# A change to a kernel

A Trainium2 kernel in raw Bass. Each change is traced through the code before it is run; then its result is given, and at the end why.

## The inputs

From the reference program:

~~~python
kernel_name = 'mk_prb_d1_jaxref_r4_4aa810'
~~~

The reference program's inputs, by name, type and shape:

~~~text
L0_attn_hidden_states: float32 [4, 1024, 512]
L0_attn_Wq: float32 [512, 2048]
L0_attn_bq: float32 [2048]
L0_attn_Wcmp: float32 [512, 1]
L0_attn_bcmp: float32 [1]
L0_attn_Wk: float32 [512, 128]
L0_attn_bk: float32 [128]
L0_attn_Wv: float32 [512, 128]
L0_attn_bv: float32 [128]
L0_attn_Wlk: float32 [512, 2048]
L0_attn_blk: float32 [2048]
L0_attn_Wlv: float32 [512, 2048]
L0_attn_blv: float32 [2048]
L0_attn_qn_w: float32 [128]
L0_attn_kn_w: float32 [128]
L0_attn_Wo: float32 [2048, 512]
L0_attn_bo: float32 [512]
L0_ffn_input2: float32 [512, 512]
L0_ffn_scale: float32 []
L0_ffn_scale1: float32 []
~~~

## The kernel

This version passes the check below. Parts that the changes do not touch are left out, as marked.

~~~python
from contextlib import ExitStack
import concourse.bass as bass
from concourse import mybir
F32 = mybir.dt.float32
F32R = mybir.dt.float32r
BF16 = mybir.dt.bfloat16
F8 = mybir.dt.float8e4
ALU = mybir.AluOpType
ACT = mybir.ActivationFunctionType
NB, SEQ, HID, NH, D = 4, 1024, 512, 16, 128
NT = SEQ // 128
KT = HID // 128
NG = NH // 2
NU = NB * NG * NT
NTT = NB * NT
NEG = -1e30
GONE = -3e38
BIG = 3.4e38
RMS_EPS = 128 * 1e-6
# ... lines 20 to 34 stand in the diff
def slots_of(u):
    s = u % 3
# ... lines 37 to 44 left out
    return ([0] if u % 8 == 0 else [0, 1]) + ([2] if u % 8 < 4 else [2, 3])
def unit_at(s, lag):
# ... lines 47 to 67 stand in the diff
def ffn_at(s, lag):
    for t in range(NTT):
        if ffn_base(t) + lag == s:
# ... lines 71 to 80 stand in the diff
    return out
CHUNKS = weight_chunks()
# ... lines 83 to 85 left out
def w_index(gi, c):
    return gi * 6 + c
def o_index(gi, c):
    return gi * 2 + c
def build(nc, x, Wq, bq, Wcmp, bcmp, Wk, bk, Wv, bv, Wlk, blk, Wlv, blv, qnw, knw, Wo, bo,
          W2, sc0, sc1, consts, tabs, ctabs, out):
    ctx = ExitStack()
    def sb(name, shape, dt=F32):
        return ctx.enter_context(nc.sbuf_tensor(name, shape, dt))
    def ps(name, shape):
        return ctx.enter_context(nc.psum_tensor(name, shape, F32))
    with ctx:
        S = {name: ctx.enter_context(nc.semaphore("s_" + name)) for name in SIGNALS}
        xh = sb("xh", [128, NT, KT, 128], F32R)
# ... lines 100 to 106 stand in the diff
        woh = sb("woh", [128, 2, 512], F32R)
        wol = sb("wol", [128, 2, 512], F32R)
        acc = sb("acc", [128, NT, 512])
# ... lines 110 to 112 left out
        qkl = sb("qkl", [128, 3, 2, 2, 128], F32R)
        v_ = sb("v", [128, 4, 2, 128])
# ... lines 115 to 122 stand in the diff
        P = sb("P", [128, 2, 2, 512])
# ... lines 124 to 129 left out
        ckl = sb("ckl", [128, 2, 256], F32R)
# ... lines 131 to 138 stand in the diff
        w2q = sb("w2q", [128, KT, 512], BF16)
        et = sb("et", [128, KT, 128])
        wkv = sb("wkv", [128, KT, 256])
# ... lines 142 to 144 left out
        wcb = sb("wcb", [128, 512])
# ... lines 146 to 163 stand in the diff
        ngr = sb("ngr", [128, 4, 2])
# ... lines 165 to 171 left out
        isc = sb("isc", [128, 5])
        bcm = sb("bcm", [128, 1])
        wrow = P[:, 1, 0, 0:256]
        bQK = ps("bQK", [128, 512])
        bVC = ps("bVC", [128, 512])
        bT = ps("bT", [128, 512])
        bS = [ps("bS0", [128, 512]), ps("bS1", [128, 512])]
        bP = [ps("bP0", [128, 512]), ps("bP1", [128, 512])]
        bY = ps("bY", [128, 512])
        ident = cst[:, C_ID:C_ID + 128]
        def flat(ap):
            return ap.rearrange("p a b c -> p (a b c)")
        def pair(ap):
# ... lines 185 to 190 stand in the diff
            a = C_MK + (0 if u % 3 == 0 or u % 8 == 0 else 128)
            return cst[:, a:a + nloc(u)]
        def w_parts(q):
            _, gi, c, _ = CHUNKS[q]
            w, src = gi % 2, wr[:, q % 2, :]
            if c < 4:
                return wh[:, w, c, 0:512], wl[:, w, c, 0:512], src
            k0 = 2 * (c - 4)
# ... lines 199 to 209 stand in the diff
                if q >= 2:
                    k2, g2, c2, _ = CHUNKS[q - 2]
                    if k2 == "o":
                        e.wait_ge(S["wolo"], o_index(g2, c2) + 1)
                    else:
                        e.wait_ge(S["split"], w_index(g2, c2) + 1)
                dst, landed = wr[:, q % 2, :], S["d_w%d" % (q % 2)]
                if kind == "o":
                    h = 2 * g + c
                    e.dma_start(dst, Wo[h * 128:(h + 1) * 128, :]).then_inc(landed, 16)
                elif c < 4:
                    d4 = dst.rearrange("p (h k d) -> p h k d", h=2, k=2)
                    for j, w in enumerate((Wq, Wlk)):
                        src = w[c * 128:(c + 1) * 128, g * 256:(g + 1) * 256].rearrange("p (h d) -> p h d", h=2)
                        e.dma_start(d4[:, :, j, :], src).then_inc(landed, 16)
                else:
                    k0 = 2 * (c - 4)
                    src = Wlv[k0 * 128:(k0 + 2) * 128, g * 256:(g + 1) * 256].rearrange("(k p) n -> p k n", p=128)
                    e.dma_start(dst.rearrange("p (k n) -> p k n", k=2), src).then_inc(landed, 16)
            def load_bias(gi):
                g = gi % NG
                if gi >= 2:
                    e.wait_ge(S["raw"], 8 * (gi - 1))
                for j, w in enumerate((bq, blk)):
                    for h in range(2):
                        o = g * 256 + h * 128
                        src = w[o:o + 128].rearrange("(a d) -> a d", a=1).broadcast_to([128, 128])
                        e.dma_start(br[:, gi % 2, h, j, :], src).then_inc(S["d_b%d" % (gi % 2)], 16)
            def load_acc(t):
                i = t % 8
                if t < 8:
                    e.dma_start(acc[:, i, :], x[0, i * 128:(i + 1) * 128, :]).then_inc(S["d_a%d" % i], 16)
                    return
                e.wait_ge(S["d_is"], 16 * (t - 7))
# ... lines 244 to 261 stand in the diff
                e.dma_start(xs[t, 1], pair(f32(xsl[:, :, :]))).then_inc(S["d_xs"], 16)
            def fetch_x(t):
# ... lines 264 to 266 left out
                e.wait_ge(S["d_xs"], 32 * (t - 7))
                e.dma_start(pair(f32(xh[:, t % 8])), xs[t, 0]).then_inc(S["d_r%d" % (t % 8)], 16)
                e.dma_start(pair(f32(xl[:, t % 8])), xs[t, 1]).then_inc(S["d_r%d" % (t % 8)], 16)
            def store(u):
                b, i = u // 64, u % 8
                if b == 0:
                    e.wait_ge(S["bo0"], i + 1)
# ... lines 274 to 303 stand in the diff
                if tile_at(s, "park") is not None and tile_at(s, "park") >= 8:
                    park_x(tile_at(s, "park"))
                if s >= NU and s < NU + 2:
# ... lines 307 to 309 left out
                if u8 is not None and (u8 // 8) % 8 == 7 and u8 + 8 < NU:
                    load_acc(u8 // 64 * 8 + 8 + u8 % 8)
                if u2 is not None and (u2 // 8) % 8 == 7 and u2 + 8 < NU:
                    fetch_x(u2 // 64 * 8 + 8 + u2 % 8)
                while qnext < len(CHUNKS) and CHUNKS[qnext][3] <= s + 1:
                    load_chunk(qnext)
# ... lines 316 to 332 stand in the diff
                e.wait_ge(S["d_o%d" % i], 16 * NB)
        def run_tensor(e):
# ... lines 335 to 340 left out
            def proj_qk(u, half):
                gi, i, w = u // 8, u % 8, u // 8 % 2
# ... lines 343 to 356 left out
            def proj_v(u):
                gi, i, w = u // 8, u % 8, u // 8 % 2
# ... lines 359 to 438 left out
            def turn_x(t):
# ... lines 440 to 449 left out
                e.matmul(bY[:, 0:128], onef[:, :], dg[:, :], start=True, stop=True).then_inc(S["bc"], 1)
                free["Y"] = ("eg", t + 1)
            def entries(t):
                e.wait_ge(S["wm"], t + 1)
                e.wait_ge(S[free["Y"][0]], free["Y"][1])
                for kt in range(KT):
                    last = e.matmul(bY[:, kt * 32:(kt + 1) * 32], xt[:, t % XR, kt * 128:(kt + 1) * 128], wm[:, :],
                                    start=True, stop=True)
                last.then_inc(S["et"], 1)
                free["Y"] = ("put_et", t + 1)
            def ckv(k):
# ... lines 461 to 467 stand in the diff
                free["Y"] = ("css", k + 1)
            def turn_ck(k):
                e.wait_ge(S["cks"], k + 1)
                e.wait_ge(S[free["T"][0]], free["T"][1])
                e.transpose(bT[:, 0:128], ckr[:, 0:128], ident).then_inc(S["ct"], 1)
                free["T"] = ("lo_ck", k + 1)
            def ffn(t):
                e.wait_ge(S["q8"], 4 + ffn_pos(t) + 1)
# ... lines 476 to 481 left out
            def blv_out(g):
                e.wait_ge(S["wolo"], o_index(g, 1) + 1)
                e.wait_ge(S[free["Y"][0]], free["Y"][1])
                if g == 0:
                    e.wait_ge(S["bl"], 1)
                for h in range(2):
                    a, al = (w[:, 2 * g + h:2 * g + h + 1].broadcast_to([128, 128]) for w in (blh, bll))
                    e.matmul(bY[:, :], a, woh[:, h, :], start=h == 0, stop=False)
                    e.matmul(bY[:, :], a, wol[:, h, :], start=False, stop=False)
                    last = e.matmul(bY[:, :], al, woh[:, h, :], start=False, stop=h == 1)
                last.then_inc(S["bw"], 1)
                free["Y"] = ("bo2", g + 1)
            e.wait_ge(S["d_c"], 16 * 5)
            for s in range(FIRST, LAST):
                u0, u1, u2, u3, u4 = (unit_at(s, lag) for lag in range(5))
                if u0 is not None:
# ... lines 498 to 510 stand in the diff
                if u0 is not None:
# ... lines 512 to 516 left out
                    turn_p(u3, 1)
# ... lines 518 to 525 stand in the diff
                    entries(tile_at(s, "et"))
                if tile_at(s, "turn") is not None:
                    turn_x(tile_at(s, "turn"))
        def run_scalar(e):
# ... lines 530 to 543 left out
            def squares(u):
# ... lines 545 to 547 left out
                for k in range(4):
                    last = e.activation(junk[:, k, :], raw[:, u % 2, k // 2, k % 2, :], ACT.Square,
                                        accum_out=ss[:, u % 4, k:k + 1])
# ... lines 551 to 558 left out
            def exp_l(u, h):
                pl = P[:, u % 2, h, 0:nloc(u)]
                e.wait_ge(S["nm"], 2 * u + h + 1)
                e.activation(pl, pl, ACT.Exp, scale=r4[:, u % 4, 2 * h:2 * h + 1], bias=nm[:, u % 4, h, 1:2],
                             accum_out=su[:, u % 4, h, 1:2]).then_inc(S["el"], 1)
            def exp_s(u, h):
# ... lines 565 to 568 left out
                e.activation(es[:, h, 0:C], bS[h][:, 256:256 + C], ACT.Exp, scale=r4[:, u % 4, 2 * h:2 * h + 1],
                             bias=nm[:, u % 4, h, 0:1]).then_inc(S["es"], 1)
# ... lines 571 to 580 left out
            def hi_wo(q):
                gi, c = CHUNKS[q][1:3]
                e.wait_ge(S["d_w%d" % (q % 2)], 16 * LANDED[q])
                if gi >= 1:
                    e.wait_ge(S["wo"], 8 * gi)
                e.activation(woh[:, c, :], wr[:, q % 2, :], ACT.Copy).then_inc(S["wohi"], 1)
            def hi_x(t):
                e.wait_ge(S["xt"], t + 1)
                if t >= 9:
                    e.wait_ge(S["d_xs"], 32 * (t - 8))
                dst = xh[:, t] if t < 8 else xsh[:, :, :]
# ... lines 592 to 613 stand in the diff
                    e.wait_ge(S["kv"], t // 4)
                e.activation(et[:, :, (t % 4) * 32:(t % 4 + 1) * 32], bY[:, 0:128].rearrange("p (k c) -> p k c", k=KT),
                             ACT.Copy).then_inc(S["put_et"], 1)
            def put_kv(k):
                b = k // 2
                e.wait_ge(S["kv"], k + 1)
# ... lines 620 to 637 left out
            for s in range(FIRST, LAST):
                u0, u1, u2, u3, u4 = (unit_at(s, lag) for lag in range(5))
# ... lines 640 to 661 left out
                if tile_at(s, "hi") is not None:
                    hi_x(tile_at(s, "hi"))
                if tile_at(s, "et") is not None:
                    put_et(tile_at(s, "et"))
                if tile_at(s, "hi") is not None:
                    cast_x(tile_at(s, "hi"))
                if u1 is not None:
                    put_v(u1)
                if tile_at(s, "ew") is not None:
                    exp_w(tile_at(s, "ew"))
                if block_at(s, "hi") is not None:
# ... lines 673 to 680 stand in the diff
                if u % 8 == 0:
# ... lines 682 to 684 left out
                e.tensor_tensor(flat(raw[:, u % 2]), bQK[:, :], flat(br[:, u // 8 % 2]), ALU.add).then_inc(S["raw"], 1)
            def rope_a(u):
                e.wait_ge(S["raw"], u + 1)
                if u >= 1:
                    e.wait_ge(S["add"], u)
# ... lines 690 to 696 stand in the diff
                if u == 0:
                    e.wait_ge(S["tab"], 1)
                e.tensor_tensor(kr, kr, wqk[:, :].unsqueeze(1).broadcast_to([128, 2, 64]),
                                ALU.mult).then_inc(S["krest"], 1)
            def eps_qk(u):
                e.wait_ge(S["sq"], u + 1)
                e.tensor_scalar(ss[:, u % 4], ss[:, u % 4], RMS_EPS, None, ALU.add, ALU.bypass).then_inc(S["veps"], 1)
            def rope_add(u):
                e.wait_ge(S["t1"], u + 1)
# ... lines 706 to 716 left out
            def mask_cmp(u, h):
                d_ = bS[h][:, 256 + width(u) - 32:256 + width(u)]
# ... lines 719 to 745 left out
            def pick(u, h):
# ... lines 747 to 750 left out
                e.scalar_tensor_tensor(out=P[:, u % 2, h, 256:256 + C], in0=rp[:, h, 0:C], scalar=GONE,
                                       in1=es[:, h, 0:C], op0=ALU.is_equal, op1=ALU.mult,
                                       accum_out=su[:, u % 4, h, 0:1]).then_inc(S["stt"], 1)
# ... lines 754 to 757 left out
            def inverse(u):
# ... lines 759 to 762 left out
                e.reciprocal(rs[:, u % 4], (su if u % 8 else rs)[:, u % 4]).then_inc(S["rs"], 1)
            def lo_c(u):
                e.wait_ge(S["hi_c"], u + 1)
                e.tensor_tensor(pair(cl[:, u % 2]), bVC[:, 256:512], f32(pair(ch[:, u % 2])),
                                ALU.subtract).then_inc(S["lo_c"], 1)
            def add_out(u):
                a = acc[:, u % 8, :]
                e.wait_ge(S["wo"], u + 1)
# ... lines 771 to 777 stand in the diff
                    e.wait_ge(S["init"], ffn_pos(u % 8) + 1)
                e.tensor_tensor(a, bY[:, :], a, ALU.add).then_inc(S["acc"], 1)
            def lo_wo(q):
                gi, c = CHUNKS[q][1:3]
# ... lines 782 to 811 stand in the diff
                if t >= 9:
                    e.wait_ge(S["d_xs"], 32 * (t - 8))
# ... lines 814 to 831 stand in the diff
                e.tensor_scalar(qb[:, :], b, 120.0, -120.0, ALU.min, ALU.max).then_inc(S["qb"], 1)
                e.wait_ge(S["qb"], n + 1)
                e.tensor_tensor(qb[:, :], b, qb[:, :], ALU.subtract).then_inc(S["qd"], 1)
            def rejoin(n):
                dst = w2q[:, n, :] if n < KT else q8[:, (n - KT) % QR, :]
                e.wait_ge(S["qd"], n + 1)
                if n >= KT + QR:
                    e.wait_ge(S["ff"], n - KT - QR + 1)
                e.scalar_tensor_tensor(out=dst, in0=qb[:, :], scalar=2.0, in1=qa[:, :], op0=ALU.mult,
# ... lines 841 to 862 stand in the diff
                e.scalar_tensor_tensor(out=a, in0=bY[:, :], scalar=isc[:, 4:5], in1=a, op0=ALU.mult,
                                       op1=ALU.add).then_inc(S["init"], 1)
            def rope_ck(k):
                e.wait_ge(S["css"], k + 1)
                e.tensor_scalar(sm[:, 13:14], sm[:, 12:13], RMS_EPS, None, ALU.add, ALU.bypass).then_inc(S["cke"], 1)
# ... lines 868 to 871 left out
                e.tensor_tensor(ct[:, 1, 32:64], ckr[:, 0:32], cB[:, k % 2, 32:64], ALU.mult).then_inc(S["cm"], 1)
                e.tensor_tensor(ckr[:, 64:128], ckr[:, 64:128], wqk[:, :], ALU.mult).then_inc(S["crest"], 1)
                e.wait_ge(S["cm"], k + 1)
                e.tensor_tensor(ckr[:, 0:64], ct[:, 0, :], ct[:, 1, :], ALU.add).then_inc(S["cadd"], 1)
# ... lines 876 to 878 left out
                e.tensor_scalar(ckr[:, 0:128], ckr[:, 0:128], sm[:, 14:15], None, ALU.mult,
                                ALU.bypass).then_inc(S["cks"], 1)
            def lo_ck(k):
                b, c = k // 2, slice((k % 2) * 128, (k % 2 + 1) * 128)
                e.wait_ge(S["hi_ck"], k + 1)
                e.tensor_tensor(ckl[:, b % 2, c], bT[:, 0:128], f32(ckh[:, b % 2, c]),
# ... lines 885 to 900 stand in the diff
                for k in range(2):
                    d_, s_ = slice(32 * k, 32 * k + 32), slice(32 - 32 * k, 64 - 32 * k)
                    e.tensor_tensor(cB[:, :, d_], cB[:, :, d_], w[:, s_].unsqueeze(1).broadcast_to([128, 2, 32]),
                                    ALU.mult)
                e.tensor_tensor(wqk[:, :], wrow[:, 64:128], wrow[:, 192:256], ALU.mult).then_inc(S["tab"], 1)
            def bias_row(g):
                e.wait_ge(S["bw"], g + 1)
                if g:
                    e.wait_ge(S["bo2"], g)
                e.tensor_tensor(bob[:, :], bob[:, :], bY[:, :], ALU.add).then_inc(S["bo2"], 1)
            e.wait_ge(S["d_c"], 16 * 5)
# ... lines 912 to 914 left out
            e.tensor_tensor(isc[:, 4:5], sm[:, 14:15], sm[:, 15:16], ALU.mult).then_inc(S["isc"], 1)
            for s in range(FIRST, LAST):
                u0, u1, u2, u3, u4 = (unit_at(s, lag) for lag in range(5))
# ... lines 918 to 924 left out
                if tile_at(s, "stats") is not None:
                    norm_stats(tile_at(s, "stats"))
# ... lines 927 to 930 left out
                if tile_at(s, "lo") is not None:
# ... lines 932 to 937 stand in the diff
                    max8(u2, 0)
                    mask_max(u2, 1)
                    neg_max(u2, 0)
# ... lines 941 to 948 stand in the diff
                    init(ffn_at(s, 3), s)
                if u4 is not None:
                    lo_c(u4)
# ... lines 952 to 959 left out
                if u1 is not None:
# ... lines 961 to 968 stand in the diff
                    if c[0] == "o" and c[3] == s:
# ... lines 970 to 976 left out
                if ffn_at(s, 0) is not None:
# ... lines 978 to 987 stand in the diff
                    e.tensor_scalar(blT[:, :], blT[:, :], 0.5, None, ALU.mult, ALU.bypass).then_inc(S["blh"], 1)
# ... lines 989 to 991 left out
                    e.tensor_tensor(bll[:, :], blT[:, :], f32(blh[:, :]), ALU.subtract).then_inc(S["bl"], 1)
        def run_gpsimd(e):
            def power_qk(u):
# ... lines 995 to 997 left out
                    e.wait_ge(S["el"], 2 * (u - 4) + 2)
# ... lines 999 to 1005 stand in the diff
            def normalise_p(u, h):
# ... lines 1007 to 1015 left out
                e.tensor_scalar(pc, pc, rs[:, u % 4, h, 0:1], 0.5, ALU.mult, ALU.mult).then_inc(S["norm"], 1)
            def rope_b(u):
                e.wait_ge(S["raw"], u + 1)
                if u >= 1:
                    e.wait_ge(S["add"], u)
                else:
                    e.wait_ge(S["tab"], 1)
# ... lines 1023 to 1029 stand in the diff
                h_, l_, src = w_parts(q)
                e.wait_ge(S["d_w%d" % (q % 2)], 16 * LANDED[q])
                if gi >= 2:
                    e.wait_ge(S["qk"], 8 * (gi - 1))
                    e.wait_ge(S["v"], 8 * (gi - 1))
                e.tensor_scalar(h_, src, 1.0, 1.0, ALU.mult, ALU.mult).then_inc(S["sh"], 1)
                e.wait_ge(S["sh"], w_index(gi, c) + 1)
                e.tensor_tensor(l_, src, f32(h_), ALU.subtract).then_inc(S["split"], 1)
# ... lines 1038 to 1045 left out
            def quant_nan(n):
                dst = w2q[:, n, :] if n < KT else q8[:, (n - KT) % QR, :]
                e.wait_ge(S["qs"], n + 1)
                if n:
                    e.wait_ge(S["q8"], n)
                e.tensor_scalar(qn[:, :], dst, BIG / 450.0, 0.0, ALU.mult, ALU.mult).then_inc(S["qn"], 1)
                e.wait_ge(S["qn"], n + 1)
                e.tensor_tensor(dst, dst, qn[:, :], ALU.add).then_inc(S["q8"], 1)
            e.memset(onef[:, :], 1.0)
            e.memset(mh[:, :], -0.5).then_inc(S["ones"], 1)
            e.wait_ge(S["ones"], 1)
            for s in range(FIRST, LAST):
                u0, u2 = unit_at(s, 0), unit_at(s, 2)
                if u0 is not None:
# ... lines 1060 to 1067 stand in the diff
                    if c[0] == "w" and c[3] == s:
                        split(q)
                if tile_at(s, "power") is not None:
                    power_x(tile_at(s, "power"))
# ... lines 1072 to 1136 left out
~~~

## The check

Each version is built for the chip and then run in the instruction-level simulator with its race detector on. The run must end, and the outputs must be finite and agree with the reference within bounds. A version can fail by a data race, a semaphore race, a deadlock, NaN or inf, wrong values, a read of memory that it has not written, or a refusal by the build. The simulator fills memory that was never written with NaN and refuses most reads of bytes that still belong to an earlier tile. The race detector takes semaphore waits and drains, with what follows from them, as order. Queue order serves between TensorE's matmuls and transposes, except in the row-tile case below; on another engine it does not order a compute instruction's write after an earlier compute instruction's read, whatever the distance. It also counts as data races, when nothing orders them, two engines on one PSUM bank and 32-partition quadrant, reads included; two matmuls from different row tiles of one tiling mode into one bank and quadrant; and two Pool instructions in which different Q7 cores both read or both write the same 16 partitions, the cores being counted from each operand's start partition. A wait on an engine's compute instruction covers its earlier compute instructions. Most reads of SBUF or PSUM bytes last written under another tensor's name are refused, padding included.

## Change 1, to the kernel above

~~~diff
--- before.py
+++ after.py
@@ -20,15 +20,15 @@
 SQD = float(D) ** 0.5
 XR, QR = 2, 2
 C_ID, C_MK, C_MG, C_SEL, C_M32, C_N = 0, 128, 512, 640, 672, 704
-AHEAD = 8
-FIRST, LAST = -9, NU + 5
+AHEAD = 6
+FIRST, LAST = -AHEAD, NU + 5
 SIGNALS = (
     "tr qk v s pt c wo xt bc et kv ct ff bw "
     "kscale hi_qk p sq el es put_v hi_c wohi hi_x b8 ew put_et css hi_ck c8 "
     "lo_qk stt rs raw t1 krest veps add ngr mc m8 ttr mr nm lo_c acc wolo bs ba xv xn wl wlb dg lo_x "
     "eg neg re wtok wm init cke cm crest cadd cks lo_ck blh bl bo2 rsc isc wk tab rs0 "
     "r4 rstd ckp norm t2 sh split bo bo0 ones qb qd qs qn q8 "
-    "d_c d_2 d_3 d_t d_x0 d_x1 d_w0 d_w1 d_b0 d_b1 d_xs d_i d_is "
+    "d_c d_3 d_t d_w0 d_w1 d_b0 d_b1 d_xs d_i0 d_i1 d_is "
     "d_r0 d_r1 d_r2 d_r3 d_r4 d_r5 d_r6 d_r7 "
     "d_a0 d_a1 d_a2 d_a3 d_a4 d_a5 d_a6 d_a7 d_o0 d_o1 d_o2 d_o3 d_o4 d_o5 d_o6 d_o7"
 ).split()
@@ -47,21 +47,21 @@
     return s - lag if 0 <= s - lag < NU else None
 def tile_base(t):
     return t - AHEAD if t < 8 else 64 * (t // 8 - 1) + 5 + 7 * (t % 8)
-LAGS = {"load": (-1, -1), "power": (0, 0), "stats": (1, 0), "norm": (1, 1), "turn": (1, 1), "hi": (1, 1),
-        "max": (2, 2), "ew": (1, 2), "lo": (2, 2), "wm": (2, 3), "et": (2, 3), "park": (0, 3)}
-BLOCK_LAGS = {"kv": (3, 4), "put": (2, 3), "rope": (4, 5), "turn": (5, 6), "hi": (4, 5), "lo": (5, 6)}
+LAGS = {"stats": 0, "power": 0, "norm": 1, "turn": 1, "hi": 1, "max": 2, "ew": 2, "lo": 2, "wm": 3, "et": 3,
+        "park": 3}
+BLOCK_LAGS = {"kv": 4, "put": 3, "rope": 4, "turn": 5, "hi": 4, "lo": 5}
 def tile_at(s, stage):
     for t in range(NTT):
-        if tile_base(t) + LAGS[stage][t >= 8] == s:
+        if tile_base(t) + LAGS[stage] == s:
             return t
     return None
 def block_at(s, stage):
     for k in range(NTT // 4):
-        if tile_base(4 * k + 3) + BLOCK_LAGS[stage][k >= 2] == s:
+        if tile_base(4 * k + 3) + BLOCK_LAGS[stage] == s:
             return k
     return None
 def ffn_base(t):
-    return 4 + 7 * t if t < 8 else tile_base(t) + 2
+    return 10 + 7 * t if t < 8 else tile_base(t) + 2
 FFN_ORDER = sorted(range(NTT), key=ffn_base)
 def ffn_pos(t):
     return FFN_ORDER.index(t)
@@ -71,10 +71,10 @@
             return t
     return None
 def weight_chunks():
-    out = []
-    for s in range(-8, NU):
+    out = [("w", 0, c, c // 2 - AHEAD) for c in range(6)]
+    for s in range(NU):
         gi, i = s // 8, s % 8
-        if i == 3 and gi >= 0:
+        if i == 3:
             out += [("o", gi, 0, s), ("o", gi, 1, s)]
         if i != 3 and i != 7 and gi + 1 < NU // 8:
             out.append(("w", gi + 1, i if i < 3 else i - 1, s))
@@ -100,7 +100,7 @@
         xl = sb("xl", [128, NT, KT, 128], F32R)
         xsh = sb("xsh", [128, KT, 128], F32R)
         xsl = sb("xsl", [128, KT, 128], F32R)
-        ini = sb("ini", [128, 512])
+        ini = sb("ini", [128, 2, 512])
         wr = sb("wr", [128, 2, 512])
         wh = sb("wh", [128, 2, KT, 768], F32R)
         wl = sb("wl", [128, 2, KT, 768], F32R)
@@ -115,8 +115,8 @@
         raw = sb("raw", [128, 2, 2, 2, 128])
         t1 = sb("t1", [128, 2, 2, 64])
         t2 = sb("t2", [128, 2, 2, 64])
-        tA = sb("tA", [128, NT, 2, 64])
-        tB = sb("tB", [128, NT, 2, 64])
+        tA = sb("tA", [128, 2, NT, 64])
+        tB = sb("tB", [128, 2, NT, 64])
         cA = sb("cA", [128, 2, 64])
         cB = sb("cB", [128, 2, 64])
         wqk = sb("wqk", [128, 64])
@@ -131,8 +131,8 @@
         cv = sb("cv", [128, 2, 2, 128])
         xt = sb("xt", [128, XR, 512])
         q8 = sb("q8", [128, QR, 512], BF16)
-        a8 = sb("a8", [128, NT, 512], F8)
-        b8 = sb("b8", [128, NT, 512], F8)
+        a8 = sb("a8", [128, NT + 1, 512], F8)
+        b8 = sb("b8", [128, NT + 1, 512], F8)
         qa = sb("qa", [128, 512], BF16)
         qb = sb("qb", [128, 512], BF16)
         qn = sb("qn", [128, 512], BF16)
@@ -146,18 +146,17 @@
         bob = sb("bob", [128, 512])
         br = sb("br", [128, 2, 2, 2, 128])
         cst = sb("cst", [128, C_N])
-        a8w = sb("a8w", [128, 512], F8)
-        b8w = sb("b8w", [128, 512], F8)
         onef = sb("onef", [128, 128])
         junk = sb("junk", [128, 5, 128], BF16)
         xs = nc.dram_tensor("xs", (NTT, 2, 128, 512), F32, kind="Internal").ap()
         inis = nc.dram_tensor("inis", (NTT, 128, 512), F32, kind="Internal").ap()
         junkd = sb("junkd", [128, 512], BF16)
         dg = sb("dg", [128, 128])
-        eg = sb("eg", [128, 128])
+        eg = sb("eg", [128, 2, 128])
         wm = sb("wm", [128, 32])
         sm = sb("sm", [128, 16])
-        st = sb("st", [128, 12])
+        smt = sb("smt", [128, 2, 12])
+        st = sb("st", [128, 2, 12])
         mh = sb("mh", [128, 4])
         ss = sb("ss", [128, 4, 4])
         r4 = sb("r4", [128, 4, 4])
@@ -185,6 +184,15 @@
             return ap.rearrange("p a b -> p (a b)")
         def f32(ap):
             return ap.bitcast(F32)
+        def rows(t):
+            return acc[:, t, :] if t < 8 else ini[:, t % 2, :]
+        def rows_loaded(e, t):
+            if t < 8:
+                e.wait_ge(S["d_a%d" % t], 16)
+            else:
+                e.wait_ge(S["d_i%d" % (t % 2)], 16 * ((t - 8) // 2 + 3))
+        def slot8(t):
+            return min(t, NT)
         def bc(ap, n):
             return ap.rearrange("(a n) -> a n", a=1).broadcast_to([128, n])
         def mask_of(u):
@@ -199,11 +207,6 @@
             return (wh[:, w, k0:k0 + 2, 512:768], wl[:, w, k0:k0 + 2, 512:768],
                     src.rearrange("p (k n) -> p k n", k=2))
         def run_sync(e):
-            def load_x(t):
-                if t >= XR:
-                    e.wait_ge(S["et"], t - XR + 1)
-                e.dma_start(xt[:, t % XR, :], x[t // 8, (t % 8) * 128:(t % 8 + 1) * 128, :]).then_inc(
-                    S["d_x%d" % (t % XR)], 16)
             def load_chunk(q):
                 kind, gi, c, _ = CHUNKS[q]
                 g = gi % NG
@@ -244,18 +247,19 @@
                 e.wait_ge(S["d_o%d" % i], 16 * (t // 8))
                 e.dma_start(acc[:, i, :], inis[t]).then_inc(S["d_a%d" % i], 16)
             def load_w2(kt):
-                if kt:
-                    e.wait_ge(S["c8"], kt)
-                e.dma_start(ini[:, :], W2[kt * 128:(kt + 1) * 128, :]).then_inc(S["d_2"], 16)
+                if kt >= 2:
+                    e.wait_ge(S["c8"], kt - 1)
+                e.dma_start(ini[:, kt % 2, :], W2[kt * 128:(kt + 1) * 128, :]).then_inc(S["d_i%d" % (kt % 2)], 16)
             def load_ini(t):
-                if t == 8:
+                if t < 10:
                     e.wait_ge(S["c8"], KT)
                 else:
-                    e.wait_ge(S["d_is"], 16 * (t - 8))
-                e.dma_start(ini[:, :], x[t // 8, (t % 8) * 128:(t % 8 + 1) * 128, :]).then_inc(S["d_i"], 16)
+                    e.wait_ge(S["d_is"], 16 * (t - 9))
+                e.dma_start(ini[:, t % 2, :], x[t // 8, (t % 8) * 128:(t % 8 + 1) * 128, :]).then_inc(
+                    S["d_i%d" % (t % 2)], 16)
             def park_ini(t):
                 e.wait_ge(S["init"], ffn_pos(t) + 1)
-                e.dma_start(inis[t], ini[:, :]).then_inc(S["d_is"], 16)
+                e.dma_start(inis[t], ini[:, t % 2, :]).then_inc(S["d_is"], 16)
             def park_x(t):
                 e.wait_ge(S["lo_x"], t + 1)
                 e.dma_start(xs[t, 0], pair(f32(xsh[:, :, :]))).then_inc(S["d_xs"], 16)
@@ -274,30 +278,40 @@
                 else:
                     e.wait_ge(S["acc"], u + 1)
                 e.dma_start(out[b, i * 128:(i + 1) * 128, :], acc[:, i, :]).then_inc(S["d_o%d" % i], 16)
+            load_acc(0)
             e.dma_start(cst[:, :], consts).then_inc(S["d_c"], 16)
-            load_x(0)
-            e.dma_start(wcb[:, :], Wcmp.rearrange("n a -> a n").broadcast_to([128, 512])).then_inc(S["d_c"], 16)
-            e.dma_start(bcm[:, :], bc(bcmp, 1)).then_inc(S["d_c"], 16)
             e.dma_start(isc[:, 0:1], bc(sc0, 1)).then_inc(S["d_c"], 16)
             e.dma_start(isc[:, 1:2], bc(sc1, 1)).then_inc(S["d_c"], 16)
             load_chunk(0)
-            load_x(1)
-            e.dma_start(wrow[:, 0:128], bc(qnw, 128)).then_inc(S["d_t"], 16)
-            e.dma_start(wrow[:, 128:256], bc(knw, 128)).then_inc(S["d_t"], 16)
-            for j in range(2):
-                e.dma_start(tA[:, :, j, :], tabs[0]).then_inc(S["d_t"], 16)
-                e.dma_start(tB[:, :, j, :], tabs[1]).then_inc(S["d_t"], 16)
-            e.dma_start(cA[:, :, :], ctabs[0]).then_inc(S["d_t"], 16)
-            e.dma_start(cB[:, :, :], ctabs[1]).then_inc(S["d_t"], 16)
+            e.dma_start(wcb[:, :], Wcmp.rearrange("n a -> a n").broadcast_to([128, 512])).then_inc(S["d_c"], 16)
+            e.dma_start(bcm[:, :], bc(bcmp, 1)).then_inc(S["d_c"], 16)
+            load_acc(1)
+            load_chunk(1)
+            load_acc(2)
+            load_acc(3)
             e.dma_start(wkv[:, :, 0:128], Wk.rearrange("(k p) n -> p k n", p=128)).then_inc(S["d_t"], 16)
             e.dma_start(wkv[:, :, 128:256], Wv.rearrange("(k p) n -> p k n", p=128)).then_inc(S["d_t"], 16)
             e.dma_start(bkv[:, 0:128], bk.rearrange("(a n) -> a n", a=1)).then_inc(S["d_t"], 16)
             e.dma_start(bkv[:, 128:256], bv.rearrange("(a n) -> a n", a=1)).then_inc(S["d_t"], 16)
+            load_chunk(2)
+            load_acc(4)
+            load_chunk(3)
+            e.dma_start(wrow[:, 0:128], bc(qnw, 128)).then_inc(S["d_t"], 16)
+            e.dma_start(wrow[:, 128:256], bc(knw, 128)).then_inc(S["d_t"], 16)
+            e.dma_start(tA[:, 1], tabs[0]).then_inc(S["d_t"], 16)
+            e.dma_start(tB[:, 1], tabs[1]).then_inc(S["d_t"], 16)
+            e.dma_start(cA[:, :, :], ctabs[0]).then_inc(S["d_t"], 16)
+            e.dma_start(cB[:, :, :], ctabs[1]).then_inc(S["d_t"], 16)
+            load_chunk(4)
+            load_acc(5)
+            load_chunk(5)
+            load_bias(0)
+            load_acc(6)
+            load_acc(7)
             e.dma_start(bob[:, :], bc(bo, 512)).then_inc(S["d_3"], 16)
             e.dma_start(blT[:, :], blv.rearrange("(h d) -> d h", d=128),
                         allow_slow_non_contiguous=True).then_inc(S["d_3"], 16)
-            load_bias(0)
-            qnext = 1
+            qnext = 6
             for s in range(FIRST, LAST):
                 u6, u2 = unit_at(s, 4 if s >= NU else 6), unit_at(s, 2)
                 u8 = unit_at(s, 8)
@@ -316,17 +330,12 @@
                     qnext += 1
                 if s % 8 == 6 and 0 < s // 8 + 1 < NU // 8:
                     load_bias(s // 8 + 1)
-                t = tile_at(s, "load")
-                if t is not None and t >= 2:
-                    load_x(t)
-                if -2 <= s < 2:
-                    load_w2(s + 2)
-                if -5 <= s < 3:
-                    load_acc(s + 5)
+                if 0 <= s < KT:
+                    load_w2(s)
                 t = ffn_at(s, 5)
                 if t is not None and t >= 8:
                     park_ini(t)
-                t = ffn_at(s, 0)
+                t = tile_at(s + 1, "stats")
                 if t is not None and t >= 8:
                     load_ini(t)
             for i in range(NT):
@@ -461,7 +470,7 @@
                 e.wait_ge(S["put_et"], 4 * k + 4)
                 e.wait_ge(S[free["Y"][0]], free["Y"][1])
                 if k == 0:
-                    e.wait_ge(S["d_t"], 16 * 12)
+                    e.wait_ge(S["d_t"], 16 * 10)
                 for kt in range(KT):
                     e.matmul(bY[:, 0:256], et[:, kt, :], wkv[:, kt, :], start=kt == 0, stop=False)
                 e.matmul(bY[:, 0:256], onef[0:1, :], bkv[:, :], start=False, stop=True).then_inc(S["kv"], 1)
@@ -498,13 +507,15 @@
                     proj_qk(u0, 0)
                 if block_at(s, "kv") is not None:
                     ckv(block_at(s, "kv"))
+                if block_at(s, "turn") is not None:
+                    turn_ck(block_at(s, "turn"))
+                if 0 <= s < 64 and s % 8 == 5:
+                    blv_out(s // 8)
                 if u2 is not None:
                     scores(u2, 0)
                     scores(u2, 1)
                 if ffn_at(s, 3) is not None:
                     ffn(ffn_at(s, 3))
-                if block_at(s, "turn") is not None:
-                    turn_ck(block_at(s, "turn"))
                 if u4 is not None:
                     values(u4, 0)
                     values(u4, 1)
@@ -518,8 +529,6 @@
                 if u4 is not None:
                     out_proj(u4, 0)
                     out_proj(u4, 1)
-                if u4 is not None and u4 < 64 and u4 % 8 == 0:
-                    blv_out(u4 // 8)
                 if u1 is not None:
                     proj_v(u1)
                 if tile_at(s, "et") is not None:
@@ -592,22 +601,22 @@
                 e.activation(pair(dst), bT[:, :], ACT.Copy).then_inc(S["hi_x"], 1)
             def cast_x(t):
                 if t >= 8:
-                    e.wait_ge(S["q8"], 4 + ffn_pos(t - 8) + 1)
-                e.activation(a8[:, t % 8, :], bT[:, :], ACT.Copy, scale=isc[:, 0:1], saturate=False)
-                e.activation(b8[:, t % 8, :], bT[:, :], ACT.Copy, scale=isc[:, 2:3],
+                    e.wait_ge(S["qd"], KT + (ffn_pos(t - 1) + 1 if t > 8 else 0))
+                e.activation(a8[:, slot8(t), :], bT[:, :], ACT.Copy, scale=isc[:, 0:1], saturate=False)
+                e.activation(b8[:, slot8(t), :], bT[:, :], ACT.Copy, scale=isc[:, 2:3],
                              saturate=False).then_inc(S["b8"], 1)
             def cast_w2(kt):
-                e.wait_ge(S["d_2"], 16 * (kt + 1))
+                e.wait_ge(S["d_i%d" % (kt % 2)], 16 * (kt // 2 + 1))
                 if kt:
-                    e.wait_ge(S["q8"], kt)
-                e.activation(a8w[:, :], ini[:, :], ACT.Copy, scale=isc[:, 1:2], saturate=False)
-                e.activation(b8w[:, :], ini[:, :], ACT.Copy, scale=isc[:, 3:4], saturate=False).then_inc(S["c8"], 1)
+                    e.wait_ge(S["qd"], kt)
+                e.activation(a8[:, NT, :], ini[:, kt % 2, :], ACT.Copy, scale=isc[:, 1:2], saturate=False)
+                e.activation(b8[:, NT, :], ini[:, kt % 2, :], ACT.Copy, scale=isc[:, 3:4], saturate=False).then_inc(S["c8"], 1)
             def exp_w(t):
                 e.wait_ge(S["neg"], t + 1)
-                if t >= 1:
-                    e.wait_ge(S["wtok"], t)
-                e.activation(eg[:, :], eg[:, :], ACT.Exp, bias=sm[:, 3:4], accum_out=sm[:, 4:5])
-                e.activation(sm[:, 5:6], sm[:, 2:3], ACT.Exp, bias=sm[:, 3:4]).then_inc(S["ew"], 1)
+                if t >= 2:
+                    e.wait_ge(S["wtok"], t - 1)
+                e.activation(eg[:, t % 2, :], eg[:, t % 2, :], ACT.Exp, bias=smt[:, t % 2, 3:4], accum_out=smt[:, t % 2, 4:5])
+                e.activation(smt[:, t % 2, 5:6], smt[:, t % 2, 2:3], ACT.Exp, bias=smt[:, t % 2, 3:4]).then_inc(S["ew"], 1)
             def put_et(t):
                 e.wait_ge(S["et"], t + 1)
                 if t >= 4:
@@ -673,8 +682,8 @@
                     hi_ck(block_at(s, "hi"))
                 if block_at(s, "put") is not None:
                     put_kv(block_at(s, "put"))
-                if -1 <= s < 3:
-                    cast_w2(s + 1)
+                if 1 <= s <= KT:
+                    cast_w2(s - 1)
         def run_vector(e):
             def put_qk(u):
                 e.wait_ge(S["qk"], u + 1)
@@ -690,7 +699,7 @@
                 else:
                     e.wait_ge(S["tab"], 1)
                 e.tensor_tensor(t1[:, :, :, :], raw[:, u % 2, :, :, 0:64],
-                                tA[:, u % 8].unsqueeze(1).broadcast_to([128, 2, 2, 64]), ALU.mult).then_inc(S["t1"], 1)
+                                tA[:, :, u % 8, :].unsqueeze(1).broadcast_to([128, 2, 2, 64]), ALU.mult).then_inc(S["t1"], 1)
             def rope_rest(u):
                 kr = raw[:, u % 2, :, 1, 64:128]
                 e.wait_ge(S["sq"], u + 1)
@@ -771,7 +780,7 @@
                 if (u // 8) % 8 != 0:
                     e.wait_ge(S["acc"], u - 7)
                 elif u < 64:
-                    e.wait_ge(S["d_a%d" % (u % 8)], 16)
+                    e.wait_ge(S["xn"], u + 1)
                 else:
                     e.wait_ge(S["bo"], u // 64 * 8 + u % 8 - 7)
                 if u < 64 and u + 4 >= ffn_base(u % 8) + 3:
@@ -782,30 +791,31 @@
                 e.wait_ge(S["wohi"], o_index(gi, c) + 1)
                 e.tensor_tensor(wol[:, c, :], wr[:, q % 2, :], f32(woh[:, c, :]), ALU.subtract).then_inc(S["wolo"], 1)
             def norm_stats(t):
-                xs = xt[:, t % XR, :]
-                e.wait_ge(S["d_x%d" % (t % XR)], 16 * (t // XR + 1))
-                if t >= 1:
-                    e.wait_ge(S["xn"], t)
-                e.bn_stats(st[:, 0:6], xs).then_inc(S["bs"], 1)
+                rows_loaded(e, t)
+                if t >= 2:
+                    e.wait_ge(S["xn"], t - 1)
+                e.bn_stats(st[:, t % 2, 0:6], rows(t)).then_inc(S["bs"], 1)
                 e.wait_ge(S["bs"], t + 1)
-                e.bn_aggr(st[:, 6:8], st[:, 0:6]).then_inc(S["ba"], 1)
+                e.bn_aggr(st[:, t % 2, 6:8], st[:, t % 2, 0:6]).then_inc(S["ba"], 1)
                 e.wait_ge(S["ba"], t + 1)
-                e.tensor_scalar(st[:, 8:9], st[:, 7:8], 1e-5, None, ALU.add, ALU.bypass).then_inc(S["xv"], 1)
+                e.tensor_scalar(st[:, t % 2, 8:9], st[:, t % 2, 7:8], 1e-5, None, ALU.add, ALU.bypass).then_inc(S["xv"], 1)
             def normalise(t):
                 xs = xt[:, t % XR, :]
                 e.wait_ge(S["rstd"], t + 1)
-                e.tensor_scalar(xs, xs, st[:, 6:7], st[:, 9:10], ALU.subtract, ALU.mult).then_inc(S["xn"], 1)
+                if t >= XR:
+                    e.wait_ge(S["et"], t - XR + 1)
+                e.tensor_scalar(xs, rows(t), st[:, t % 2, 6:7], st[:, t % 2, 9:10], ALU.subtract, ALU.mult).then_inc(S["xn"], 1)
                 e.wait_ge(S["xn"], t + 1)
                 e.tensor_tensor_reduce(junkd[:, :], xs, wcb[:, :], 1.0, 0.0, ALU.mult, ALU.add,
-                                       sm[:, 0:1]).then_inc(S["wl"], 1)
+                                       smt[:, t % 2, 0:1]).then_inc(S["wl"], 1)
                 e.wait_ge(S["wl"], t + 1)
-                if t >= 1:
-                    e.wait_ge(S["ew"], t)
-                e.tensor_scalar(sm[:, 2:3], sm[:, 0:1], bcm[:, 0:1], None, ALU.add, ALU.bypass).then_inc(S["wlb"], 1)
+                if t >= 2:
+                    e.wait_ge(S["ew"], t - 1)
+                e.tensor_scalar(smt[:, t % 2, 2:3], smt[:, t % 2, 0:1], bcm[:, 0:1], None, ALU.add, ALU.bypass).then_inc(S["wlb"], 1)
                 e.wait_ge(S["wlb"], t + 1)
                 if t >= 1:
                     e.wait_ge(S["bc"], t)
-                e.tensor_scalar(dg[:, :], ident, sm[:, 2:3], None, ALU.mult, ALU.bypass).then_inc(S["dg"], 1)
+                e.tensor_scalar(dg[:, :], ident, smt[:, t % 2, 2:3], None, ALU.mult, ALU.bypass).then_inc(S["dg"], 1)
             def lo_x(t):
                 hi, lo = (xh[:, t], xl[:, t]) if t < 8 else (xsh[:, :, :], xsl[:, :, :])
                 e.wait_ge(S["b8"], t + 1)
@@ -814,18 +824,20 @@
                 e.tensor_tensor(pair(lo), bT[:, :], f32(pair(hi)), ALU.subtract).then_inc(S["lo_x"], 1)
             def group_max(t):
                 e.wait_ge(S["bc"], t + 1)
-                e.tensor_tensor_reduce(eg[:, :], bY[:, 0:128], cst[:, C_MG:C_MG + 128], 1.0, GONE, ALU.add, ALU.max,
-                                       sm[:, 9:10]).then_inc(S["eg"], 1)
+                if t >= 2:
+                    e.wait_ge(S["ew"], t - 1)
+                e.tensor_tensor_reduce(eg[:, t % 2, :], bY[:, 0:128], cst[:, C_MG:C_MG + 128], 1.0, GONE, ALU.add, ALU.max,
+                                       smt[:, t % 2, 9:10]).then_inc(S["eg"], 1)
                 e.wait_ge(S["eg"], t + 1)
-                e.tensor_scalar(sm[:, 3:4], sm[:, 9:10], -1.0, None, ALU.mult, ALU.bypass).then_inc(S["neg"], 1)
+                e.tensor_scalar(smt[:, t % 2, 3:4], smt[:, t % 2, 9:10], -1.0, None, ALU.mult, ALU.bypass).then_inc(S["neg"], 1)
             def excess(n):
                 if n < KT:
                     e.wait_ge(S["c8"], n + 1)
-                    a, b = a8w[:, :], b8w[:, :]
+                    a, b = a8[:, NT, :], b8[:, NT, :]
                 else:
                     t = FFN_ORDER[n - KT]
                     e.wait_ge(S["b8"], t + 1)
-                    a, b = a8[:, t % 8, :], b8[:, t % 8, :]
+                    a, b = a8[:, slot8(t), :], b8[:, slot8(t), :]
                 if n:
                     e.wait_ge(S["qs"], n)
                 e.tensor_scalar(qa[:, :], a, 240.0, -240.0, ALU.min, ALU.max)
@@ -841,22 +853,19 @@
                                        op1=ALU.add).then_inc(S["qs"], 1)
             def weights4(t):
                 e.wait_ge(S["ew"], t + 1)
-                e.reciprocal(sm[:, 10:11], sm[:, 4:5]).then_inc(S["re"], 1)
+                e.reciprocal(smt[:, t % 2, 10:11], smt[:, t % 2, 4:5]).then_inc(S["re"], 1)
                 e.wait_ge(S["re"], t + 1)
-                e.tensor_tensor(sm[:, 11:12], sm[:, 10:11], sm[:, 5:6], ALU.mult).then_inc(S["wtok"], 1)
+                e.tensor_tensor(smt[:, t % 2, 11:12], smt[:, t % 2, 10:11], smt[:, t % 2, 5:6], ALU.mult).then_inc(S["wtok"], 1)
                 e.wait_ge(S["wtok"], t + 1)
                 if t >= 1:
                     e.wait_ge(S["et"], t)
-                e.tensor_scalar(wm[:, :], cst[:, C_SEL:C_SEL + 32], sm[:, 11:12], None, ALU.mult,
+                e.tensor_scalar(wm[:, :], cst[:, C_SEL:C_SEL + 32], smt[:, t % 2, 11:12], None, ALU.mult,
                                 ALU.bypass).then_inc(S["wm"], 1)
             def init(t, s):
+                a = rows(t)
                 e.wait_ge(S["ff"], ffn_pos(t) + 1)
-                if t >= 8:
-                    a = ini[:, :]
-                    e.wait_ge(S["d_i"], 16 * (t - 7))
-                else:
-                    a = acc[:, t, :]
-                    e.wait_ge(S["d_a%d" % t], 16)
+                e.wait_ge(S["xn"], t + 1)
+                if t < 8:
                     done = [u for u in range(t, 64, 8) if u < s - 4]
                     if done:
                         e.wait_ge(S["acc"], done[-1] + 1)
@@ -885,16 +894,16 @@
                                 ALU.subtract).then_inc(S["lo_ck"], 1)
             def tables():
                 b8_ = [128, NT, 64]
-                e.wait_ge(S["d_t"], 16 * 12)
+                e.wait_ge(S["d_t"], 16 * 10)
                 for j in range(2):
                     w = wrow[:, j * 128:(j + 1) * 128]
                     if j:
                         e.tensor_scalar(w, w, SQD, None, ALU.mult, ALU.bypass).then_inc(S["wk"], 1)
                         e.wait_ge(S["wk"], 1)
-                    e.tensor_tensor(tA[:, :, j, :], tA[:, :, j, :], w[:, 0:64].unsqueeze(1).broadcast_to(b8_), ALU.mult)
+                    e.tensor_tensor(tA[:, j], tA[:, 1], w[:, 0:64].unsqueeze(1).broadcast_to(b8_), ALU.mult)
                     for k in range(2):
                         d_, s_ = slice(32 * k, 32 * k + 32), slice(32 - 32 * k, 64 - 32 * k)
-                        e.tensor_tensor(tB[:, :, j, d_], tB[:, :, j, d_],
+                        e.tensor_tensor(tB[:, j, :, d_], tB[:, 1, :, d_],
                                         w[:, s_].unsqueeze(1).broadcast_to([128, NT, 32]), ALU.mult)
                 w = wrow[:, 128:256]
                 e.tensor_tensor(cA[:, :, :], cA[:, :, :], w[:, 0:64].unsqueeze(1).broadcast_to([128, 2, 64]), ALU.mult)
@@ -932,6 +941,10 @@
                     lo_x(tile_at(s, "lo"))
                 if tile_at(s, "wm") is not None:
                     weights4(tile_at(s, "wm"))
+                if block_at(s, "lo") is not None:
+                    lo_ck(block_at(s, "lo"))
+                if 0 <= s < 64 and s % 8 == 5:
+                    bias_row(s // 8)
                 if u2 is not None:
                     mask_cmp(u2, 0)
                     mask_max(u2, 0)
@@ -941,8 +954,6 @@
                     strike(u2, 0)
                 if tile_at(s, "norm") is not None:
                     normalise(tile_at(s, "norm"))
-                if block_at(s, "lo") is not None:
-                    lo_ck(block_at(s, "lo"))
                 if u2 is not None:
                     mask_cmp(u2, 1)
                 if ffn_at(s, 3) is not None:
@@ -961,8 +972,6 @@
                     lo_qk(u1)
                 if u4 is not None:
                     add_out(u4)
-                if u4 is not None and u4 < 64 and u4 % 8 == 0:
-                    bias_row(u4 // 8)
                 if block_at(s, "rope") is not None:
                     rope_ck(block_at(s, "rope"))
                 for q, c in enumerate(CHUNKS):
@@ -978,10 +987,10 @@
                     excess(KT + ffn_pos(ffn_at(s, 0)))
                 if ffn_at(s, 1) is not None:
                     rejoin(KT + ffn_pos(ffn_at(s, 1)))
-                if 0 <= s < KT:
-                    excess(s)
-                    rejoin(s)
-                if s == -6:
+                if 2 <= s < 2 + KT:
+                    excess(s - 2)
+                    rejoin(s - 2)
+                if s == 2 - AHEAD:
                     tables()
                 if s == 0:
                     e.wait_ge(S["d_3"], 32)
@@ -999,7 +1008,7 @@
                 e.tensor_tensor(r4[:, u % 4], ss[:, u % 4], mh[:, 0:4], ALU.pow).then_inc(S["r4"], 1)
             def power_x(t):
                 e.wait_ge(S["xv"], t + 1)
-                e.tensor_tensor(st[:, 9:10], st[:, 8:9], mh[:, 0:1], ALU.pow).then_inc(S["rstd"], 1)
+                e.tensor_tensor(st[:, t % 2, 9:10], st[:, t % 2, 8:9], mh[:, 0:1], ALU.pow).then_inc(S["rstd"], 1)
             def power_ck(k):
                 e.wait_ge(S["cke"], k + 1)
                 e.tensor_tensor(sm[:, 14:15], sm[:, 13:14], mh[:, 0:1], ALU.pow).then_inc(S["ckp"], 1)
@@ -1023,7 +1032,7 @@
                 for k in range(2):
                     d_, s_ = slice(32 * k, 32 * k + 32), slice(32 - 32 * k, 64 - 32 * k)
                     last = e.tensor_tensor(t2[:, :, :, d_], raw[:, u % 2, :, :, s_],
-                                           tB[:, u % 8, :, d_].unsqueeze(1).broadcast_to([128, 2, 2, 32]), ALU.mult)
+                                           tB[:, :, u % 8, d_].unsqueeze(1).broadcast_to([128, 2, 2, 32]), ALU.mult)
                 last.then_inc(S["t2"], 1)
             def split(q):
                 _, gi, c, _ = CHUNKS[q]
@@ -1060,8 +1069,8 @@
                     rope_b(u0)
                 if ffn_at(s, 2) is not None:
                     quant_nan(KT + ffn_pos(ffn_at(s, 2)))
-                if 1 <= s <= KT:
-                    quant_nan(s - 1)
+                if 3 <= s < 3 + KT:
+                    quant_nan(s - 3)
                 if block_at(s, "rope") is not None:
                     power_ck(block_at(s, "rope"))
                 for q, c in enumerate(CHUNKS):
~~~

### Trace

1. The diff, in order.
- AHEAD 8→6, FIRST −6; SIGNALS loses d_2, d_x0, d_x1 and d_i, gains d_i0 and d_i1.
- LAGS and BLOCK_LAGS become single numbers; ffn_base for t<8 is 10+7t; the first six weight chunks sit at s=−6,−6,−5,−5,−4,−4.
- ini gets 2 slots; tA and tB change layout; a8 and b8 get a ninth slot and a8w, b8w go; eg, st and the new smt get 2 slots.
- rows, rows_loaded and slot8 are new; load_x goes; load_w2, load_ini and park_ini use ini[t%2]; the preamble is reordered; d_t counts 10.
- turn_ck, lo_ck, blv_out and bias_row move earlier in the loop body; blv_out(g) and bias_row(g) go from s=8g+4 to s=8g+5.
- cast_x, cast_w2, exp_w, norm_stats, normalise, group_max, excess, weights4, init, tables, power_x, rope_a and rope_b follow the new buffers.

2. Preamble. d_c has cst, isc 0, isc 1, wcb, bcm: 5, and "16 * 5" agrees. d_t has wkv 2, bkv 2, wrow 2, tA, tB, cA, cB: 10, and "16 * 10" agrees. load_chunk(2) waits for split 1, made on Pool at s=−6 from chunk 0, already issued. Chunk 3 waits for split 2, also s=−6. Chunk 4 waits for split 3, at s=−5 behind power_x(0), which needs only d_a0 and d_c work issued before. tables() at s=−4 needs DMAs issued before chunk 4. No cycle in the printed part.

3. tables(): does j=1 overwrite tA[:, 1] while j=0 still reads it? Between them stand the tensor_scalar with `.then_inc(S["wk"], 1)` and `e.wait_ge(S["wk"], 1)`; a wait covers the engine's earlier instructions. The same wait serves tB. The read tA[:, :, u % 8, :] is [128,2,64], broadcast to t1's [128,2,2,64]. Closed.

4. acc as norm input. bn_stats and normalise read acc[:, t] after d_a. add_out(u<8) waits xn u+1, and init waits xn t+1, so both writes follow the normalise read. Closed by those xn waits.

5. Two-slot scratch. norm_stats(t) waits xn t−1, that is, tile t−2. smt 2 is rewritten after ew t−1; that ew stands behind neg t−1, which covers the dg read. smt 3 and eg: group_max waits ew t−1. smt 4 and 5: exp_w waits wtok t−1. smt 11: its last reader wm(t−2) is covered because weights4(t−1) waited for et t−1, whose matmul waited for wm. Closed.

6. xt. normalise(t) waits et t−1, so entries(t−2) has read the slot. With tiles one step apart, both fall in the same s: t=7 at s=2 waits for entries(5), at the end of tensor's s=2. Tensor's turn_ck(0) at s=2 frees T by lo_ck, which now comes before normalise on Vector; weights4(5) too. The position of rope_add and the transposes of u1 is in left-out lines, so this cannot be settled further; no printed line makes a cycle.

7. a8/b8 slot 8. cast_w2(kt) waits qd kt: kt=1 at s=2 waits for excess(0) on Vector at s=2, which needs c8≥1 from s=1. cast_x(8) at s=6 waits qd 4; excess(3) is at s=5. cast_x(9) at s=13 waits qd 5, since ffn_pos(8)=0 (base 7, ahead of tile 0 at 10). cast_x(16) waits for tile 15's excess. The qd increment is on the last reader. Closed.

8. ini landings. d_i0: W2 0 and 2 give 32, tile 8 gives 48; the wait is 16*(0+3)=48. d_i1: W2 1 and 3, tile 9: 48, the wait is 48. Tile 10: 64 on both sides. load_w2(2) waits c8 1, the cast of slot 0. load_ini(8) at s=4 and load_ini(9) at s=11 wait c8 4. Correct.

9. ini reuse. load_ini(t) waits `16 * (t - 9)` on d_is: tile t−2 parked. Is tile t−1's park already issued by then? load_ini(t) runs at s=tile_base(t)−1, park_ini(t−1) at tile_base(t−1)+7. Bases 5, 12, 19: load_ini(10) at s=18, park 9 at s=19, so just park 8 counts. load_ini(15): base 54, s=53, waits 96 (parks 8 to 13); park 14 is at 49... precisely, base 47, ffn_base 49, park s=54. All well inside a batch.

10. Across a batch edge. tile_base(16)=64+5=69, so load_ini(16) is at s=68. Park 15 is at 56+5=61. So sync issues park 14 at s=54 and park 15 at s=61, then waits d_is ≥ 16*7=112, though 128 can arrive. The last d_is wait before both was 96. Does anything between prove park 14 landed? load_acc(8) to (12) at s=64 to 68 wait 16 to 80, already met. load_acc(14), which waits 112, is at s=70. park_ini(15) waits init, which follows xn, ff and d_i1, none of which waits d_is. Nothing closes it.

11. So with 96 reached, 112 can be made of park 14's sixteen, or of eight from each park, or of park 15's sixteen. The Trainium skill's DMA page says completion is not FIFO per issuing engine, and that two DMAs in flight on one semaphore can satisfy a wait before the first has landed. Slot 0 is then overwritten by load_ini(16) while park 14 may still read it. The old wait `16 * (t - 8)` asked at t=16 for 128, everything issued, and at t=15 for 112 before park 15 existed; so both ambiguous mixes were absent. The edge recurs: load_ini(24) at s=132 waits 240 with parks 22 (s=118) and 23 (s=125) issued. load_acc(14) at s=70 waits the same 112.

12. d_xs for comparison: fetch_x(8) at s=58 waits 32; hi_x(15) already needed 224 before park_x(15) could follow lo_x(15). Unambiguous.

13. blv_out(g) at s=8g+5 reads woh/wol of chunk s=8g+3; hi_wo of the next group waits wo 8(g+1), and those out_proj calls follow on tensor. Its Y wait can be on eg (turn_x(10) at s=20, blv_out(2) at s=21); group_max's place is left out, and must be before bias_row. At s=5, ckv(1) leaves Y to css, which scalar's put_kv from s=4 supplies. No fault shown.

14. Space: ini +2048, eg +512, st and smt +144, the fp8 slots net 0, about 2.6 KiB more; the total cannot be formed.

15. Weighing: the only fault in the printed lines is d_is at s=68, present on every schedule as an ambiguous wait, with the data race on ini slot 0 its consequence. It would be met as a semaphore race. The remaining doubt is the detector's treatment of two same-queue DMAs, and a hidden ordering cycle around s=2 or s=21.

Verdict before the run: it fails with a semaphore race (chance of passing: 27 in 100).

### Result

The version passed the check. It also gave the right result on a Trainium2 chip.

## Why change 1 passed

A near version deadlocked:

~~~text
DeadlockException: Deadlock detected!
simulate(): machine quiescent with 49 timeline(s) still parked — deadlock:
  core 0 I-1315: parked on SemWait { wait: SyncWait { sync_type: semaphore, id: 150, ant_name: Some("s_xn"), wait_mode: sem_ge_imm, wait_value: Some(1), wait_reg: None }, receive_overhead_ns: 29 }
  core 0 I-20590: parked on SemWait { wait: SyncWait { sync_type: semaphore, id: 107, ant_name: Some("s_xt"), wait_mode: sem_ge_imm, wait_value: Some(1), wait_reg: None }, receive_overhead_ns: 8 }
[cut]
~~~

From that version to this one (the hunks that bear on the fault; 3 others are left out):

~~~diff
--- before.py
+++ after.py
@@ -153,8 +153,9 @@
         junkd = sb("junkd", [128, 512], BF16)
         dg = sb("dg", [128, 128])
-        eg = sb("eg", [128, 128])
+        eg = sb("eg", [128, 2, 128])
         wm = sb("wm", [128, 32])
         sm = sb("sm", [128, 16])
-        st = sb("st", [128, 12])
+        smt = sb("smt", [128, 2, 12])
+        st = sb("st", [128, 2, 12])
         mh = sb("mh", [128, 4])
         ss = sb("ss", [128, 4, 4])
@@ -792,11 +793,11 @@
             def norm_stats(t):
                 rows_loaded(e, t)
-                if t >= 1:
-                    e.wait_ge(S["xn"], t)
-                e.bn_stats(st[:, 0:6], rows(t)).then_inc(S["bs"], 1)
+                if t >= 2:
+                    e.wait_ge(S["xn"], t - 1)
+                e.bn_stats(st[:, t % 2, 0:6], rows(t)).then_inc(S["bs"], 1)
                 e.wait_ge(S["bs"], t + 1)
-                e.bn_aggr(st[:, 6:8], st[:, 0:6]).then_inc(S["ba"], 1)
+                e.bn_aggr(st[:, t % 2, 6:8], st[:, t % 2, 0:6]).then_inc(S["ba"], 1)
                 e.wait_ge(S["ba"], t + 1)
-                e.tensor_scalar(st[:, 8:9], st[:, 7:8], 1e-5, None, ALU.add, ALU.bypass).then_inc(S["xv"], 1)
+                e.tensor_scalar(st[:, t % 2, 8:9], st[:, t % 2, 7:8], 1e-5, None, ALU.add, ALU.bypass).then_inc(S["xv"], 1)
             def normalise(t):
                 xs = xt[:, t % XR, :]
@@ -804,16 +805,16 @@
                 if t >= XR:
                     e.wait_ge(S["et"], t - XR + 1)
-                e.tensor_scalar(xs, rows(t), st[:, 6:7], st[:, 9:10], ALU.subtract, ALU.mult).then_inc(S["xn"], 1)
+                e.tensor_scalar(xs, rows(t), st[:, t % 2, 6:7], st[:, t % 2, 9:10], ALU.subtract, ALU.mult).then_inc(S["xn"], 1)
                 e.wait_ge(S["xn"], t + 1)
                 e.tensor_tensor_reduce(junkd[:, :], xs, wcb[:, :], 1.0, 0.0, ALU.mult, ALU.add,
-                                       sm[:, 0:1]).then_inc(S["wl"], 1)
+                                       smt[:, t % 2, 0:1]).then_inc(S["wl"], 1)
                 e.wait_ge(S["wl"], t + 1)
-                if t >= 1:
-                    e.wait_ge(S["ew"], t)
-                e.tensor_scalar(sm[:, 2:3], sm[:, 0:1], bcm[:, 0:1], None, ALU.add, ALU.bypass).then_inc(S["wlb"], 1)
+                if t >= 2:
+                    e.wait_ge(S["ew"], t - 1)
+                e.tensor_scalar(smt[:, t % 2, 2:3], smt[:, t % 2, 0:1], bcm[:, 0:1], None, ALU.add, ALU.bypass).then_inc(S["wlb"], 1)
                 e.wait_ge(S["wlb"], t + 1)
                 if t >= 1:
                     e.wait_ge(S["bc"], t)
-                e.tensor_scalar(dg[:, :], ident, sm[:, 2:3], None, ALU.mult, ALU.bypass).then_inc(S["dg"], 1)
+                e.tensor_scalar(dg[:, :], ident, smt[:, t % 2, 2:3], None, ALU.mult, ALU.bypass).then_inc(S["dg"], 1)
             def lo_x(t):
                 hi, lo = (xh[:, t], xl[:, t]) if t < 8 else (xsh[:, :, :], xsl[:, :, :])
@@ -1006,5 +1009,5 @@
             def power_x(t):
                 e.wait_ge(S["xv"], t + 1)
-                e.tensor_tensor(st[:, 9:10], st[:, 8:9], mh[:, 0:1], ALU.pow).then_inc(S["rstd"], 1)
+                e.tensor_tensor(st[:, t % 2, 9:10], st[:, t % 2, 8:9], mh[:, 0:1], ALU.pow).then_inc(S["rstd"], 1)
             def power_ck(k):
                 e.wait_ge(S["cke"], k + 1)
~~~

The easiest break is Vector's own order in the warm-up, where the first eight tiles come one step apart. `LAGS` now gives "stats" 0 and "norm" 1. At s=−5 Vector therefore issues `norm_stats(1)` first and `normalise(0)` later in the same pass.

The near version had `if t >= 1: e.wait_ge(S["xn"], t)`. `norm_stats(1)` then waits for xn 1, which only `normalise(0)`, behind it on the same engine, can raise. The message agrees: I-1315 is parked on `s_xn`, value 1. It names no engine, so I-1315 may be this wait or another reader of xn 1, such as one in `turn_x(0)`, whose lines are left out; either way xn never reached 1. I-20590, on `s_xt` value 1, is likely `hi_x(0)`, starved because no tile was normalised.

The passing version waits `if t >= 2: e.wait_ge(S["xn"], t - 1)`. For tile 2 at s=−4 that is xn 1, issued at s=−5, so every such wait looks back at work already queued. The second slot makes this safe: `bn_stats` for tile t writes `st[:, t % 2, 0:6]` while tile t−1's mean and rstd stay in the other slot, also in `power_x`.

In the kernel before the change the same wait was harmless. For t<8 both lags were 1, so `normalise(t-1)` came a step earlier; for t=8 it came five steps earlier, and for t>8 tiles were at least seven steps apart.

The deciding rule, that one engine's waits block what it issues later, follows from the code and the message.

The trace in hindsight. The forecast rested on steps 10, 11 and 15. Their arithmetic recounts: `load_ini(16)` at s=68 waits `16 * (t - 9)` = 112 with parks 14 and 15 issued. But "Nothing closes it" in step 10 is false. At s=65 sync runs `fetch_x(15)`, which waits for 256 on d_xs, all that was issued, so `park_x(15)` is complete; that one was issued at s=57, behind park 14 on the same queue, and both move 128 partitions over all 16 engines. Step 12 looked at `fetch_x(8)` only. Whether the detector accepted the wait for this reason is not shown. The passing version still has that wait. The Trainium skill's DMA page warns about two DMAs in flight on one semaphore, but it also says that an engine's semaphore increment lands only after that engine's earlier writes. By that rule park 14, issued at s=54, has landed before s=68. The wait for 112 does not prove this by itself; it leans on earlier waits, such as the d_xs wait before it.

Step 5 treated `e.wait_ge(S["xn"], t - 1)` only as slot protection. It never placed `norm_stats(t)` and `normalise(t-1)` in Vector's order, which was the real liveness risk. The new `LAGS`, `tile_base` and the loop, with "stats" printed above "norm", would have shown both the danger and its cure. Step 6 did such placing for `xt`, and step 7 for the casts.

To carry over. When a change moves a pipeline stage earlier by a step, list for each wait in it whether the increment it needs is issued before or after it on the same engine, at the tightest tile spacing. If the wait is relaxed by one tile, check that every buffer it guarded has a second slot.
